# A change to a kernel

A Trainium2 kernel in raw Bass for eight cores. Each change is traced through the code before it is run; then its result is given, and at the end why.

## The inputs

The reference program's inputs, by name, type and shape, before any split over the cores:

~~~text
x: float32 [128, 64, 512]
cond_2048: float32 [128, 512]
L0_cond_coupling: float32 [512, 512]
L0_cond_bias: float32 [512]
L1_cond_W_emb: float32 [512, 1024]
L1_cond_b_emb: float32 [1024]
L1_cond_g_norm: float32 [512]
L1_cond_W_qkv: float32 [512, 1536]
L1_cond_g_q: float32 [32]
L1_cond_g_k: float32 [32]
L1_cond_W_out: float32 [512, 512]
~~~

## The kernel

This version passes the check below. Parts that the changes do not touch are left out, as marked.

~~~python
from contextlib import ExitStack
import numpy as np
import concourse.bass as bass
from concourse import mybir
F32 = mybir.dt.float32
F32R = mybir.dt.float32r
F16 = mybir.dt.float16
I32 = mybir.dt.int32
ALU = mybir.AluOpType
ACT = mybir.ActivationFunctionType
AX = mybir.AxisListType
CORES = 8
# ... lines 13 to 15 left out
STAGES = 4
# ... lines 17 to 19 left out
    half = 0.5 * DT
# ... lines 21 to 34 left out
def fhn_attention_program():
    B, T, N = 16, 64, 512
    C = N // P
    CB = C * B
    HALF = CB // 2
# ... lines 40 to 43 left out
    TT = P // B
    TILES = T // TT
    PAIRS = B * T // P
    INST = T * STAGES
    SLOTS = TT * STAGES
# ... lines 49 to 51 left out
    assert TT * B == P and 2 * T == P and C * P == N and G == C
    STEP, BASE, PNEXT = rk4_weights()
    Q1, Q2, Q3, Q4, PP, DR = range(6)
    STEP_IN = [STEP[3], STEP[0], STEP[1], STEP[2]]
    GAIN = [[float(BASE[s][i] * STEP_IN[i] / STEP[s]) for i in range(4)] for s in range(4)]
    PGAIN = [float(BASE[s][PP] / STEP[s]) for s in range(4)]
    QTOP = [float(PNEXT[i] * STEP_IN[i]) for i in range(4)]
    PTOP = float(PNEXT[PP])
    FACTORS = STEP_IN + [(h ** 3 / 3.0) ** 0.5 for h in STEP_IN] + [CLAMP / STEP_IN[0], -CLAMP / STEP_IN[0], CLAMP - P_SHIFT, -CLAMP - P_SHIFT]
    SQ_LIMIT = STEP_IN[0] * CLAMP ** 2 / 3.0
    assert all(abs(BASE[s][DR] / STEP[s] - 1.0) < 1e-12 for s in range(4)) and abs(PNEXT[DR]) < 1e-15
    for s in range(4):
        GAIN[s][s] += STEP_IN[s]
    assert PGAIN[0] == -1.0
    nc = bass.Bass("TRN2", target_bir_lowering=False)
    def dram_in(name, shape):
        return nc.dram_tensor(name, shape, F32, kind="ExternalInput").ap()
    x_T = dram_in("x_T", (P, T, C, B))
    cond_T = dram_in("cond_T", (P, C, B))
    coup_T = dram_in("coup_T", (P, C, N))
    bias_c = dram_in("bias_c", (P, C))
    b_emb_c = dram_in("b_emb_c", (P, 2 * C))
    g_norm_c = dram_in("g_norm_c", (P, C))
    w_emb = dram_in("w_emb", (P, C, 2 * N))
    w_qkv = dram_in("w_qkv", (P, C, 3 * N))
    w_out = dram_in("w_out", (P, C, N))
    g_q = dram_in("g_q", (D,))
    g_k = dram_in("g_k", (D,))
    out = nc.dram_tensor("out", (B, T, N), F32, kind="ExternalOutput").ap()
    x1_scratch = nc.dram_tensor("x1_scratch", (B, T, N), F32, kind="Internal").ap()
    v_scratch = nc.dram_tensor("v_scratch", (B, 2, T, N), F32, kind="Internal").ap()
    with ExitStack() as ctx:
        def sb(name, shape, dt=F32):
            return ctx.enter_context(nc.sbuf_tensor(name, shape, dt))
# ... lines 86 to 92 stand in the diff
        q1, p_sum, own0 = (ps_own_use[:, k, :] for k in range(3))
        base = ps_own_use[:, 3:3 + STAGES, :]
        def ps_chunk(chunk):
            return psum[:, 2 * (chunk // 2), (chunk % 2) * B:(chunk % 2 + 1) * B]
        ps_tile = [psum[:, 4 if tile == TILES - 1 else 6, :] for tile in range(TILES)]
        ps_sumsq = [a[:, 0:1] for a in ps_tile]
        ps_qkv = [psum[:, 5 + n, :] for n in range(3)]
        ps_shift, ps_gain = (psum[:, 5 + n, 0:CB].rearrange("p (c b) -> p c b", b=B) for n in range(2))
        ps_O, ps_oT, ps_Y = [psum[:, 0, :], psum[:, 6, :]], psum[:, 1, :], psum[:, 7, :]
        ps_S = psum[:, 2:4, :].rearrange("p a n -> p (a n)")
        ps_PT = psum[:, 4:6, :].rearrange("p a n -> p (a n)")
        ident = sb("ident", [P, P])
        ident_16 = sb("ident_16", [P, P], F16)
        ones = sb("ones", [P, P])
        minus_half = sb("minus_half", [P, 1])
        coup_f32 = sb("coup_f32", [P, C, N])
        coup_hi = sb("coup_hi", [P, C, N], F16)
        coup_lo = sb("coup_lo", [P, C, N], F16)
        coup_max = sb("coup_max", [P, C + 1])
        first_tanh = sb("first_tanh", [P, 1])
        bias_col = sb("bias_col", [P, C])
        bias_s = sb("bias_s", [P, C])
        b_emb_col = sb("b_emb_col", [P, 2 * C])
        g_norm_col = sb("g_norm_col", [P, C])
        gq_col = sb("gq_col", [P, 1])
        gk_col = sb("gk_col", [P, 1])
        gqk_col = sb("gqk_col", [P, 1])
# ... lines 120 to 127 left out
        scale = sb("scale", [P, 1])
        unscale = sb("unscale", [P, 1])
        factors = sb("factors", [P, 2 * STAGES + 4])
        scaled_factors = sb("scaled_factors", [P, 2 * STAGES + 4])
        q_scale, sq_scale = scaled_factors[:, 0:STAGES], scaled_factors[:, STAGES:2 * STAGES]
        q_limit, p_limit = scaled_factors[:, 2 * STAGES:2 * STAGES + 2], scaled_factors[:, 2 * STAGES + 2:2 * STAGES + 4]
        x_all = sb("x_all", [P, T, CB])
        cond_sb = sb("cond_sb", [P, C, B])
        q_first = sb("q_first", [P, CB])
        stage_out = [sb(f"stage_out{s}", [P, CB]) for s in range(STAGES)]
        tanh_step = [sb(f"tanh_step{k}", [P, CB]) for k in range(2)]
        tanh_f32 = [sb(f"tanh_f32{k}", [P, CB]) for k in range(2)]
        tanh_first = sb("tanh_first", [P, C, B], F16)
        tanh_moved = sb("tanh_moved", [P, C, B], F16)
        tanh_delta = sb("tanh_delta", [P, C, B], F16)
# ... lines 143 to 145 left out
        p_part = sb("p_part", [P, STAGES, CB])
        pd_part = sb("pd_part", [P, STAGES, CB])
# ... lines 148 to 151 left out
        known = [sb(f"known{k}", [P, CB]) for k in range(2)]
        gs = sb("gs", [P, C, B])
        shift = sb("shift", [P, C, B])
        x1_tile = [sb(f"x1_tile{k}", [P, C, B, TT]) for k in range(2)]
# ... lines 156 to 169 left out
        KT = staged[:, 0:G * B * T].rearrange(all_tokens, b=B, t=T)
        QT_parts = [staged[:, G * B * T:3 * G * B * T // 2].rearrange(all_tokens, b=B, t=T),
                    coup_f32[:, :, :].rearrange("p c n -> p (c n)").rearrange(all_tokens, b=B, t=T)]
# ... lines 173 to 206 left out
        input_ready, tanh_f32_ready, tanh_first_ready, delta_ready, coupled = (
            sem(n) for n in ("input_ready", "tanh_f32_ready", "tanh_first_ready", "delta_ready", "coupled"))
        moved_ready, moved_used, ident_16_ready = (sem(n) for n in ("moved_ready", "moved_used", "ident_16_ready"))
        sq_ready, own_ready, base_ready, known_ready = (
            sem(n) for n in ("sq_ready", "own_ready", "base_ready", "known_ready"))
# ... lines 212 to 236 left out
        def tanh_of(n):
            return tanh_f32[n % 2] if n % STAGES else tanh_step[n // STAGES % 2]
        def stage_in(n):
            return q_first if n == 0 else stage_out[(n - 1) % STAGES]
        LAST = TILES - 1
# ... lines 242 to 249 left out
        def to_steps(a):
            return a.unsqueeze(2).to_broadcast([P, B, TT])
# ... lines 252 to 274 left out
        def _(sp):
# ... lines 276 to 278 left out
            def load_x(k):
                steps = slice(k * T // XCH, (k + 1) * T // XCH)
# ... lines 281 to 292 left out
            for tile in range(TILES):
                steps = slice(tile * TT, (tile + 1) * TT)
# ... lines 295 to 325 left out
        def _(pe):
# ... lines 327 to 348 left out
            def sum_squares(tile, chunks):
                if tile:
                    pe.wait_ge(x1_row_ready, 2 * tile)
                for c in chunks:
# ... lines 353 to 371 left out
            def project(run, lo, hi):
                tile = run - 1
                for j in range(lo // 2, (hi + 1) // 2):
# ... lines 375 to 379 left out
                    first = part == (1 if tile == LAST else 0)
                    if first and r < C:
                        pe.wait_ge(xg_hi_ready, C * run + c + 1)
                    if first and r >= 2 * C:
# ... lines 384 to 393 left out
                                pe.wait_ge(KT_ready, 2 * tile)
                        else:
                            pe.wait_ge(v_scaled, 2 * tile)
                    if run == 0 and r == C:
                        pe.wait_ge(wqkv_lo_ready, PART_PIECES * (part + 1))
                    mm = pe.matmul(ps_qkv[part][:, n0:n1], a[:, c, :], w[:, c, part * N + n0:part * N + n1],
                                   start=(r == 0 and n0 == 0), stop=(r == PRODUCTS - 1 and n1 == N), skip_group_check=True)
                    if r == PRODUCTS - 1 and n1 == N:
                        mm.then_inc(qkv_done, 1)
            def couple(n):
                first, second = range(2), range(2, C)
                def products(w, x, ks, chunks, after=None, anew=False):
                    for k in ks:
                        for chunk in chunks:
                            mm = pe.matmul(ps_chunk(chunk), w[:, k, chunk * P:(chunk + 1) * P], x[:, k, :],
                                           start=(anew and k == 0 and chunk % 2 == 0), stop=(k == C - 1), skip_group_check=True)
                            if after and k == ks[0] and chunk == chunks[0]:
                                mm._wait_ge(*after)
                    return mm
                def sum_issued(x, anew=False):
                    pe.matmul(ps_issued, ident_16[:, :], x[:, :, :].rearrange("p c b -> p (c b)"), start=anew, stop=True, skip_group_check=True)
                if n == 0:
                    pe.wait_ge(tanh_first_ready, 1)
                    pe.wait_ge(coup_hi_ready, C)
                    products(coup_hi, tanh_first, range(C), range(C), anew=True)
                    pe.wait_ge(ident_16_ready, 1)
                    sum_issued(tanh_first, anew=True)
# ... lines 421 to 434 stand in the diff
            pe.wait_ge(ident_ready, 1)
            for n in range(INST):
                couple(n)
                background(n)
            for slot in range(INST, INST + LASTS):
                background(slot)
            project(LAST + 1, 2 * PRODUCTS, 2 * (PRODUCTS + C))
            pe.wait_ge(x1_row_ready, 2 * LAST)
            pe.wait_ge(x1_sq_summed, 1)
            pe.matmul(ps_sumsq[LAST], x1_sq_sum[:, :], ones[:, 0:1], start=True, stop=True).then_inc(sumsq_ready, 1)
            project(LAST + 1, 2 * (PRODUCTS + C), 4 * PRODUCTS)
            project(LAST + 1, 0, 2 * PRODUCTS)
            turn(LAST)
            project(LAST + 1, 4 * PRODUCTS, 6 * PRODUCTS)
            turn_qk(LAST, 1, range(G), ps_qkv[1])
            turn_qk(LAST, 0, range(G // 2), ps_qkv[0])
            pe.wait_ge(KT_ready, 2 * TILES)
            turn_qk(LAST, 0, range(G // 2, G), ps_qkv[1])
            def scores(i):
                pe.wait_ge(QT_ready, 2 * TILES)
                pe.wait_ge(KT_diag_act, i + 1)
                pe.wait_ge(KT_diag_dve, i + 1)
                for g in range(G):
                    if i and g % (G // 2) == 0:
                        pe.wait_ge(shifted_ready, 2 * i - 1 + g // (G // 2))
                    for b in range(2):
                        mm = pe.matmul(ps_S[b * T:(b + 1) * T, g * HG * T:(g + 1) * HG * T],
# ... lines 462 to 472 left out
                if i >= 2:
                    pe.wait_ge(o_ready, i - 1)
                pe.wait_ge(PT_copied, i + 1)
                pe.wait_ge(v_loaded[i % 2], 16 * (i // 2) + 16)
                for hp in range(HP):
                    for b in range(2):
                        mm = pe.matmul(ps_O[i % 2][b * T:(b + 1) * T, hp * 2 * D:(hp + 1) * 2 * D],
                                       PT[:, hp, b * T:(b + 1) * T], v_in[i % 2][:, b, hp * 2 * D:(hp + 1) * 2 * D],
                                       start=True, stop=True)
                mm.then_inc(O_ready, 1)
            def transpose_o(i):
                pe.wait_ge(o_ready, i + 1)
                if i:
                    pe.wait_ge(oT_lo_ready, i)
                for c in range(C):
                    mm = pe.transpose(ps_oT[:, c * P:(c + 1) * P], o_row[:, c * P:(c + 1) * P], ident[:, :])
                mm.then_inc(oT_ready, 1)
            def project_out(i, groups):
                for j in groups:
                    a, w = ((oT_hi, wout_hi), (oT_hi, wout_lo), (oT_lo, wout_hi))[j]
                    if j == 0:
                        if i:
                            pe.wait_ge(Y_copied, i)
                        pe.wait_ge(oT_hi_ready, i + 1)
                    if j == 2:
                        pe.wait_ge(oT_lo_ready, i + 1)
                    for c in range(C):
# ... lines 500 to 506 stand in the diff
            pe.wait_ge(v_row_ready, 2 * TILES)
            pe.wait_ge(x1_row_ready, 2 * TILES)
            transpose_probs(0)
            pe.wait_ge(wout_lo_ready, len(OUT_PIECES))
            for i in range(PAIRS):
                attend(i)
                if i:
                    project_out(i - 1, (0, 1, 2))
                if i + 1 < PAIRS:
                    transpose_probs(i + 1)
                if i + 2 < PAIRS:
                    scores(i + 2)
                transpose_o(i)
            project_out(PAIRS - 1, (0, 1, 2))
        @block.scalar
        def _(act):
            to_q = [act.alloc_register(f"to_q{s}") for s in range(STAGES)]
            to_sq = [act.alloc_register(f"to_sq{s}") for s in range(STAGES)]
            def background(slot):
                if WQKV_AT <= slot < WQKV_AT + len(QKV_PIECES):
                    c, j = QKV_PIECES[slot - WQKV_AT]
                    cols = slice(j * PIECE, (j + 1) * PIECE)
                    if slot == WQKV_AT:
                        act.wait_ge(wqkv_in, 16)
                    act.activation(wqkv_hi[:, c, cols], wqkv_f32[:, c, cols], ACT.Copy).then_inc(wqkv_hi_ready, 1)
                if WOUT_AT <= slot < WOUT_AT + len(OUT_PIECES):
                    c, j = OUT_PIECES[slot - WOUT_AT]
                    cols = slice(j * PIECE, (j + 1) * PIECE)
# ... lines 535 to 546 left out
                for tile, i in at(slot):
# ... lines 548 to 562 left out
                    for j in (j for j in range(4) if QK_COPY_AT[j] == i):
# ... lines 564 to 568 left out
                        act.activation(qk_row[:, j * PIECE:(j + 1) * PIECE], ps_qkv[part][:, half * PIECE:(half + 1) * PIECE],
                                       ACT.Copy, scale=rms_col[:, 0:1]).then_inc(qk_scaled, 1)
                    if i in V_COPY_AT:
# ... lines 572 to 576 left out
                        act.activation(one_in_two(v_row[:, e, :], e), one_in_two(ps_qkv[2], e),
                                       ACT.Copy, scale=rms_col[:, 0:1]).then_inc(v_scaled, 1)
# ... lines 579 to 584 left out
            def keep_qk(tile, part, bank, halves=range(2)):
                steps = slice(tile * TT, (tile + 1) * TT)
# ... lines 587 to 589 left out
                    act.wait_ge(wqkv_lo_ready, len(QKV_PIECES))
                for k in halves:
                    turned = bank[:, k * PIECE:(k + 1) * PIECE].rearrange("p (g b t) -> p g b t", g=G // 2, t=TT)
                    for g in range(G // 2):
                        if part == 0:
                            o = act.activation(QT_parts[k][:, g, :, steps], turned[:, g, :, :], ACT.Copy, scale=gqk_col[:, 0:1])
                        else:
                            o = act.activation(KT[:, k * G // 2 + g, :, steps], turned[:, g, :, :], ACT.Copy)
                    o.then_inc((QT_ready, KT_ready)[part], 1)
            def split_xg(tile, c):
                act.wait_ge(xg_ready, C * tile + c + 1)
                if tile:
                    act.wait_ge(qkv_done, 3 * tile)
                act.activation(xg_hi[(tile + 1) % 2][:, c, :], xg[:, c, :], ACT.Copy).then_inc(xg_hi_ready, 1)
            def copy_x1_row(tile, half):
                cols = slice(half * PIECE, (half + 1) * PIECE)
                act.wait_ge(x1_turned, tile + 1)
                if tile:
                    act.wait_ge(x1_stored, 16 * tile)
                act.activation(x1_row[:, cols], ps_tile[tile][:, cols], ACT.Copy).then_inc(x1_row_ready, 1)
            def split_p(t):
                act.wait_ge(p_ready, t + 1)
                for s in range(1, STAGES):
                    act.activation(p_part[:, s, :], p_state[:, :], ACT.Copy, scale=PGAIN[s]).then_inc(p_part_ready, 1)
            def start_p(t):
                act.activation(p_first[:, :], p_state[:, :], ACT.Copy, scale=PTOP).then_inc(p_sum_first, 1)
            def tanh(n):
# ... lines 617 to 626 stand in the diff
            act.dma_start(bias_col[:, :], bias_c).then_inc(cols_in, 16)
            act.wait_ge(half_ready, 1)
            act.activation(first_tanh[:, :], minus_half[:, :], ACT.Tanh)
            act.wait_ge(scalars_ready, 1)
            for n in range(INST):
                t, s = divmod(n, STAGES)
                if t == 0:
                    act.reg_load(to_q[s], q_scale[0:1, s:s + 1].bitcast(I32))
                    act.reg_load(to_sq[s], sq_scale[0:1, s:s + 1].bitcast(I32))
                tanh(n)
                if n == 0:
                    for c in range(C // 2):
                        act.activation(coup_hi[:, c, :], coup_f32[:, c, :], ACT.Copy, scale=scale[:, 0:1]).then_inc(coup_hi_ready, 1)
                act.activation(ps_sq, stage_in(n)[:, :], ACT.Square, scale=to_sq[s]).then_inc(sq_ready, 1)
                if s == 0:
                    split_p(t)
                    start_p(t)
                background(n)
            def spread_KT(i):
                if i == 0:
                    act.wait_ge(zeros_ready, 3)
                    act.wait_ge(KT_ready, 2 * TILES)
                if i >= 2:
                    act.wait_ge(S_ready, 2 * i - 2)
                for h in range(HG // 2):
                    r = slice(h * D, (h + 1) * D)
                    o = act.activation(KT_diag[i % 2][r, :, :, h, :], KT[r, :, 2 * i:2 * i + 2, :], ACT.Copy)
# ... lines 654 to 659 left out
            for slot in range(INST, INST + LASTS):
# ... lines 661 to 673 left out
            def exp(i):
# ... lines 675 to 677 left out
                for half in range(2):
                    h = slice(half * HP, (half + 1) * HP)
# ... lines 680 to 709 left out
        def _(dve):
            stt = dve.scalar_tensor_tensor
            def mean_square(tile):
# ... lines 713 to 715 left out
                dve.tensor_scalar(mean_sq[:, :], ps_sumsq[tile], 1.0 / N, EPS, ALU.mult, ALU.add).then_inc(mean_ready, 1)
            def sum_heads(tile, j):
                heads = slice(j * HEADS // 2, (j + 1) * HEADS // 2)
# ... lines 719 to 721 left out
                dve.tensor_reduce(head_sum[:, heads], qk_sq[:, j % 2, :].rearrange("p (h d) -> p h d", d=D), AX.X, ALU.add).then_inc(qk_sum_ready, 1)
# ... lines 723 to 732 left out
            def norm_heads(part):
                row = qk_row[:, part * N:(part + 1) * N].rearrange("p (h d) -> p h d", d=D)
                dve.wait_ge(head_rms_ready, 4 * LAST + 2 * (1 - part) + 2)
                dve.tensor_tensor(row, row, head_rms[:, part * HEADS:(part + 1) * HEADS].unsqueeze(2).to_broadcast([P, HEADS, D]),
                                  ALU.mult).then_inc(qk_normed, 2)
            def spread_KT(i):
# ... lines 739 to 743 left out
                for h in range(HG // 2, HG):
                    r = slice(h * D, (h + 1) * D)
                    o = dve.tensor_copy(KT_diag[i % 2][r, :, :, h, :], KT[r, :, 2 * i:2 * i + 2, :])
                o.then_inc(KT_diag_dve, 1)
            def last_tile():
                dve.wait_ge(xg_lo_ready, C * TILES)
                for c in range(C):
                    dve.wait_ge(x1_ready, T)
                    dve.tensor_tensor(by_step(xg[:, c, :]), by_step(x1_flat(LAST)[:, c, :]), to_steps(gs[:, c, :]),
                                      ALU.mult).then_inc(xg_ready, 1)
                dve.wait_ge(x1_sq_ready, C * TILES)
                dve.tensor_reduce(x1_sq_sum[:, :], x1_sq[:, :, :].rearrange("p c n -> p n c"), AX.X, ALU.add).then_inc(x1_sq_summed, 1)
                for c in range(C):
                    dve.wait_ge(xg_hi_ready, C * TILES + c + 1)
                    dve.tensor_tensor(xg_lo[TILES % 2][:, c, :], xg[:, c, :], xg_hi[TILES % 2][:, c, :].bitcast(F32),
                                      ALU.subtract).then_inc(xg_lo_ready, 1)
# ... lines 760 to 763 left out
                for k, part in enumerate((1, 0)):
                    cols = slice(part * N, (part + 1) * N)
                    heads = slice(part * HEADS, (part + 1) * HEADS)
                    dve.wait_ge(qkv_done, 3 * TILES + k + 1)
                    stt(qk_row[:, cols], ps_qkv[part], rms_col[:, 0:1], shift_rows[:, cols], ALU.mult, ALU.add).then_inc(qk_row_ready, 2)
                    dve.wait_ge(head_eps_ready, 4 * LAST)
                    dve.wait_ge(qk_sq_ready, 4 * LAST + 2 * k + 2)
                    dve.tensor_reduce(head_sum[:, heads], qk_sq[:, :, :].rearrange("p k (h d) -> p (k h) d", d=D), AX.X, ALU.add).then_inc(qk_sum_ready, 2)
                norm_heads(1)
                for e in range(2):
                    dve.wait_ge(qkv_done, 3 * TILES + 3)
                    dve.wait_ge(v_stored, 32 * LAST)
                    stt(one_in_two(v_row[:, e, :], e), one_in_two(ps_qkv[2], e), rms_col[:, 0:1],
                        one_in_two(shift_rows[:, 2 * N:3 * N], e), ALU.mult, ALU.add).then_inc(v_row_ready, 1)
                spread_KT(0)
                norm_heads(0)
                dve.wait_ge(qk_turned, 2 * TILES)
                dve.wait_ge(gqk_ready, 1)
                for g in range(G // 2, G):
                    o = dve.tensor_scalar(QT_parts[1][:, g - G // 2, :, LAST * TT:T],
                                          ps_qkv[1][:, g * P:(g + 1) * P].rearrange("p (b t) -> p b t", t=TT),
                                          gqk_col[:, 0:1], None, ALU.mult)
                o.then_inc(QT_ready, 1)
            def scale_and_shift(step):
                cols = lambda a: a.unsqueeze(2).to_broadcast([P, C, B])
                if step == 0:
                    dve.wait_ge(emb_cols_in, 32)
                    dve.wait_ge(emb_done, C)
                    dve.tensor_tensor(shift[:, :, :], ps_shift, cols(b_emb_col[:, C:2 * C]), ALU.add).then_inc(emb_ready, 1)
                elif step == 1:
                    dve.wait_ge(emb_done, 2 * C)
                    dve.tensor_tensor(gs[:, :, :], ps_gain, cols(b_emb_col[:, 0:C]), ALU.add).then_inc(emb_step, 1)
                else:
                    dve.wait_ge(emb_step, 1)
                    stt(gs[:, :, :], gs[:, :, :], 1.0, cols(g_norm_col[:, :]), ALU.add, ALU.mult).then_inc(emb_ready, 1)
            def head_gains(step):
                if step == 0:
                    dve.wait_ge(gcols_in, 16 * 2 * HG)
                    dve.tensor_tensor(gqk_col[:, :], gq_col[:, :], gk_col[:, :], ALU.mult).then_inc(gqk_step, 1)
# ... lines 803 to 818 stand in the diff
                    dve.wait_ge(x1_turned, tile - 1)
                    dve.wait_ge(x1_sq_ready, C * (tile - 1))
                    dve.wait_ge(xg_ready, C * (tile - 1))
                stt(x1_tile[tile % 2][:, :, :, k], q1[:, :].rearrange("p (c b) -> p c b", b=B), q_scale[:, 0:1],
                    x_all[:, t, :].rearrange("p (c b) -> p c b", b=B), ALU.mult, ALU.add)._wait_ge(q1_ready, t + 2).then_inc(x1_ready, 1)
            def add_to(dst, src, weight, other):
                return stt(dst, src, weight, other, ALU.mult, ALU.add)
            def add_to_p(t, s):
                if s == 0:
# ... lines 828 to 846 stand in the diff
            def find_known(n):
                dve.wait_ge(base_ready, n + 1)
                dve.tensor_tensor(known[n % 2][:, :], base[:, n % STAGES, :], own[:, :],
                                  ALU.subtract)._wait_ge(own_ready, n + 1).then_inc(known_ready, 1)
            def clip_p(t):
                dve.tensor_scalar(p_state[:, :], p_sum[:, :], p_limit[:, 0:1], p_limit[:, 1:2], ALU.min,
                                  ALU.max)._wait_ge(p_sum_step, STAGES * (t + 1)).then_inc(p_ready, 1)
            def stage0(t):
                n = STAGES * t
                if t:
# ... lines 857 to 867 stand in the diff
                add_to(base0[:, :], q1[:, :], GAIN[0][0], pd_part[:, 0, :])._wait_ge(pd_ready, 2 * t + 1).then_inc(base_ready, 1)
                dve.wait_ge(q1_copied, t + 1)
                stt(own0[:, :], ps_sq, SQ_LIMIT, q1_copy[:, :], ALU.min, ALU.mult)._wait_ge(sq_ready, n + 1).then_inc(own_ready, 1)
                dve.wait_ge(base_ready, n + 1)
                dve.tensor_tensor(known[n % 2][:, :], base0[:, :], own0[:, :], ALU.subtract)._wait_ge(own_ready, n + 1).then_inc(known_ready, 1)
            def stage1(t):
                n = STAGES * t + 1
# ... lines 875 to 882 stand in the diff
                find_known(n)
# ... lines 884 to 907 stand in the diff
                clip_p(t)
            def find_scale():
                for c in range(C):
                    dve.wait_ge(coup_in[c], 16)
                    dve.tensor_reduce(coup_max[:, c:c + 1], coup_f32[:, c, :], AX.X, ALU.max, apply_absolute_value=True).then_inc(max_ready1, 1)
                dve.wait_ge(max_ready1, C)
                dve.tensor_reduce(coup_max[:, C:C + 1], coup_max[:, 0:C], AX.X, ALU.max).then_inc(max_ready1, 1)
                dve.wait_ge(max_spread, 1)
                steps = [0]
                def then(instruction):
                    instruction.then_inc(scale_step, 1)
                    steps[0] += 1
                    dve.wait_ge(scale_step, steps[0])
                one = 1 << 23
                bits = lambda a: a[:, :].bitcast(I32)
                then(dve.tensor_scalar(bits(exponent), psum[:, 7, 0:1].bitcast(I32), 0xFF * one, None, ALU.bitwise_and))
                then(dve.tensor_scalar(bits(exponent), bits(exponent), float((127 - 30) * one), float((127 + 50) * one), ALU.max, ALU.min))
                dve.tensor_scalar(bits(unscale), bits(exponent), float(-14 * one), None, ALU.add).then_inc(scale_ready, 1)
                dve.tensor_scalar(bits(scale), bits(exponent), -1.0, float((127 + 14 + 127) * one), ALU.mult, ALU.add).then_inc(scale_ready, 1)
# ... lines 927 to 933 stand in the diff
                for c in range(C // 2, C):
                    dve.tensor_scalar(coup_hi[:, c, :], coup_f32[:, c, :], scale[:, 0:1], None, ALU.mult).then_inc(coup_hi_ready, 1)
                dve.tensor_scalar(q1[:, :], flat, scale[:, 0:1], 1.0 / STEP_IN[0], ALU.mult, ALU.mult).then_inc(q1_ready, 1)
                dve.tensor_scalar(q1_copy[:, :], flat, scale[:, 0:1], 1.0 / STEP_IN[0], ALU.mult, ALU.mult).then_inc(q1_copied, 1)
            def split_coupling():
                for c in range(C):
                    if c == 0:
                        dve.wait_ge(coup_hi_ready, C)
                    stt(coup_lo[:, c, :], coup_f32[:, c, :], scale[:, 0:1], coup_hi[:, c, :], ALU.mult, ALU.subtract).then_inc(coup_lo_ready, 1)
# ... lines 943 to 950 stand in the diff
                background(slot)
            last_tile()
            S = ps_S.rearrange("p (h k) -> p h k", k=T)
            halves = [slice(half * HP, (half + 1) * HP) for half in range(2)]
            def row_max(i, half):
                h = halves[half]
                dve.wait_ge(S_ready, 2 * i + half + 1)
                dve.tensor_reduce(neg_max[:, h], S[:, h, :], AX.X, ALU.max, negate=True).then_inc(max_ready, 1)
            def take_max(i, half):
                h = halves[half]
                dve.wait_ge(max_ready, 2 * i + half + 1)
                dve.tensor_tensor(shifted[:, h, :], S[:, h, :], neg_max[:, h].unsqueeze(2).to_broadcast([P, HP, T]),
                                  ALU.add).then_inc(shifted_ready, 1)
            def sum_probs(i, half):
                h = halves[half]
                dve.wait_ge(probs_ready, 2 * i + half + 1)
                dve.tensor_reduce(row_sum[:, h], probs[:, h, :], AX.X, ALU.add).then_inc(sum_ready, 1)
            def invert_sum(i):
                dve.wait_ge(sum_ready, 2 * i + 2)
                dve.reciprocal(row_rcp[i % 2][:, :], row_sum[:, :]).then_inc(rcp_ready, 1)
            def norm_o(i):
                dve.wait_ge(rcp_ready, i + 1)
                dve.wait_ge(O_ready, i + 1)
                if i:
                    dve.wait_ge(resid_ready, i)
                    dve.wait_ge(oT_ready, i)
                dve.tensor_tensor(o_row.rearrange("p (h d) -> p h d", d=D), ps_O[i % 2].rearrange("p (h d) -> p h d", d=D),
                                  row_rcp[i % 2][:, :].unsqueeze(2).to_broadcast([P, HEADS, D]), ALU.mult).then_inc(o_ready, 1)
            def split_oT(i):
                dve.wait_ge(oT_hi_ready, i + 1)
                flat = "p c n -> p (c n)"
                dve.tensor_tensor(oT_lo[:, :, :].rearrange(flat), ps_oT, oT_hi[:, :, :].bitcast(F32).rearrange(flat),
                                  ALU.subtract).then_inc(oT_lo_ready, 1)
# ... lines 984 to 997 left out
                sum_probs(1, half)
            invert_sum(1)
            for i in range(PAIRS):
                norm_o(i)
                if i + 3 < PAIRS:
                    spread_KT(i + 3)
                if i + 2 < PAIRS:
                    for half in range(2):
                        row_max(i + 2, half)
                    for half in range(2):
                        take_max(i + 2, half)
                split_oT(i)
                if i + 2 < PAIRS:
                    for half in range(2):
                        sum_probs(i + 2, half)
                    invert_sum(i + 2)
        @block.gpsimd
        def _(pool):
            def make_drive(t):
                x_wait(pool, t)
                pool.tensor_scalar(x_scaled[:, :], x_all[:, t, :], scale[:, 0:1], None, ALU.mult).then_inc(x_scaled_ready, 1)
                pool.wait_ge(x_scaled_ready, t + 1)
                pool.tensor_tensor(drive[:, :].rearrange("p (c b) -> p c b", b=B), x_scaled[:, :].rearrange("p (c b) -> p c b", b=B),
                                   bias_s[:, :].unsqueeze(2).to_broadcast([P, C, B]), ALU.add).then_inc(drive_ready, 1)
            def add_drive0(t):
                pool.wait_ge(drive_ready, t + 1)
# ... lines 1024 to 1030 stand in the diff
                                   tanh_step[(t - 1) % 2][:, :], ALU.subtract).then_inc(moved_ready, 1)
            def add_drive(t):
                pool.wait_ge(p_part_ready, 3 * t + 3)
                pool.tensor_tensor(pd_part[:, 1:STAGES, :], p_part[:, 1:STAGES, :],
                                   drive[:, :].unsqueeze(1).to_broadcast([P, STAGES - 1, CB]), ALU.add).then_inc(pd_ready, 1)
            def head_roots(done, first, heads, pieces):
                h = slice(first, first + heads)
                pool.wait_ge(qk_sum_ready, done + pieces)
                pool.tensor_scalar(head_eps[:, h], head_sum[:, h], D * EPS, None, ALU.add).then_inc(head_eps_ready, pieces)
                pool.wait_ge(head_eps_ready, done + pieces)
                if done >= 4:
                    pool.wait_ge(qk_normed, done - 4 + pieces)
                pool.tensor_tensor(head_rms[:, h], head_eps[:, h], minus_half[:, 0:1].to_broadcast([P, heads]), ALU.pow).then_inc(head_rms_ready, pieces)
            def norm_heads(tile, j):
                row = qk_row[:, j * PIECE:(j + 1) * PIECE].rearrange("p (h d) -> p h d", d=D)
                pool.wait_ge(head_rms_ready, 4 * tile + j + 1)
                pool.wait_ge(qk_sq_ready, 4 * tile + j + 1)
                pool.tensor_tensor(row, row, head_rms[:, j * HEADS // 2:(j + 1) * HEADS // 2].unsqueeze(2).to_broadcast([P, HEADS // 2, D]),
                                   ALU.mult).then_inc(qk_normed, 1)
            def root(tile):
                if tile == 0:
                    pool.wait_ge(half_ready, 1)
                else:
                    pool.wait_ge(v_scaled, 2 * tile)
                pool.wait_ge(mean_ready, tile + 1)
                pool.tensor_tensor(rms_col[:, :], mean_sq[:, :], minus_half[:, :], ALU.pow).then_inc(rms_col_ready, 1)
            def background(slot):
                for hi, lo, f32, pieces, slots, hi_ready, lo_ready in (
                        (wqkv_hi, wqkv_lo, wqkv_f32, QKV_PIECES, WQKV_LO_AT, wqkv_hi_ready, wqkv_lo_ready),
                        (wout_hi, wout_lo, wout_f32, OUT_PIECES, WOUT_LO_AT, wout_hi_ready, wout_lo_ready)):
                    for k in (k for k in range(len(pieces)) if slots[k] == slot):
                        c, j = pieces[k]
                        cols = slice(j * PIECE, (j + 1) * PIECE)
                        pool.wait_ge(hi_ready, k + 1)
                        pool.tensor_tensor(lo[:, c, cols], f32[:, c, cols], hi[:, c, cols].bitcast(F32), ALU.subtract).then_inc(lo_ready, 1)
                for c in (c for c in range(C) if SHIFT_LO_AT[c] == slot):
                    pool.wait_ge(xg_hi_ready, c + 1)
                    pool.tensor_tensor(by_step(xg_lo[0][:, c, :]), to_steps(shift[:, c, :]), by_step(xg_hi[0][:, c, :].bitcast(F32)),
                                       ALU.subtract).then_inc(xg_lo_ready, 1)
# ... lines 1070 to 1075 left out
                for tile, i in at(slot):
                    for c in (c for c in range(C) if XG_AT[c] == i):
# ... lines 1078 to 1082 left out
                        pool.tensor_tensor(by_step(xg[:, c, :]), by_step(x1_flat(tile)[:, c, :]), to_steps(gs[:, c, :]),
                                           ALU.mult).then_inc(xg_ready, 1)
                    if i == RMS_AT:
                        root(tile)
                    for c in (c for c in range(C) if LO_AT[c] == i):
                        pool.wait_ge(xg_hi_ready, C * (tile + 1) + c + 1)
                        k = (tile + 1) % 2
                        pool.tensor_tensor(xg_lo[k][:, c, :], xg[:, c, :], xg_hi[k][:, c, :].bitcast(F32), ALU.subtract).then_inc(xg_lo_ready, 1)
                    for j in (j for j in range(4) if QK_ADD_AT[j] == i):
                        cols = slice(j * PIECE, (j + 1) * PIECE)
                        pool.wait_ge(qk_scaled, len(QK_COPY_AT) * tile + j + 1)
                        pool.wait_ge(shift_rows_ready, 4)
                        pool.tensor_tensor(qk_row[:, cols], qk_row[:, cols], shift_rows[:, cols], ALU.add).then_inc(qk_row_ready, 1)
# ... lines 1096 to 1100 left out
                    for e in (e for e in range(2) if V_ADD_AT[e] == i):
# ... lines 1102 to 1104 left out
                        pool.tensor_tensor(row, row, one_in_two(shift_rows[:, 2 * N:3 * N], e), ALU.add).then_inc(v_row_ready, 1)
            def start():
                pool.wait_ge(factors_ready, len(FACTORS))
                pool.wait_ge(scale_ready, 1)
                pool.tensor_scalar(scaled_factors[:, 0:2 * STAGES], factors[:, 0:2 * STAGES], unscale[:, 0:1], None,
                                   ALU.mult).then_inc(scalars_ready, 1)
                pool.wait_ge(scale_ready, 2)
                pool.tensor_scalar(scaled_factors[:, 2 * STAGES:], factors[:, 2 * STAGES:], scale[:, 0:1], None,
                                   ALU.mult).then_inc(scalars_ready, 1)
# ... lines 1114 to 1128 left out
            for n in range(INST):
                t, s = divmod(n, STAGES)
# ... lines 1131 to 1139 left out
            for slot in range(INST, INST + LASTS):
# ... lines 1141 to 1144 left out
            def residual(i):
# ... lines 1146 to 1149 left out
                pool.tensor_tensor(resid[i % 2][:, :], o_row, x1_in[i % 2][:, :], ALU.add).then_inc(resid_ready, 1)
            def add_y(i):
# ... lines 1152 to 1155 left out
                pool.tensor_tensor(y_row[i % 2], resid[i % 2][:, :], y_copy, ALU.add).then_inc(y_ready, 1)
# ... lines 1157 to 1162 left out
def kernel(x, cond_2048, L0_cond_coupling, L0_cond_bias, L1_cond_W_emb, L1_cond_b_emb, L1_cond_g_norm,
# ... lines 1164 to 1177 left out
    for core in range(CORES):
        own = slice(core * b, (core + 1) * b)
# ... lines 1180 to 1186 left out
~~~

## The check

Each version is built for the chip and then run in the instruction-level simulator with its race detector on. The run must end, and the outputs must be finite and agree with the reference within bounds. A version can fail by a data race, a semaphore race, a deadlock, NaN or inf, wrong values, a read of memory that it has not written, or a refusal by the build. The simulator fills memory that was never written with NaN and refuses most reads of bytes that still belong to an earlier tile.

## Change 1, to the kernel above

~~~diff
--- before.py
+++ after.py
@@ -86,7 +86,7 @@
         def sem(name):
             return ctx.enter_context(nc.semaphore(name))
         psum = ctx.enter_context(nc.psum_tensor("psum", [P, 8, 512], F32))
-        ps_couple = [psum[:, 2 * h, 0:HALF] for h in range(2)]
+        ps_couple = psum[:, 0:4, 0:HALF].rearrange("p (h two) x -> p h two x", two=2)[:, :, 0, :]
         ps_issued = psum[:, 4, 0:CB]
         ps_sq = psum[:, 3, 0:CB]
         ps_own_use = psum[:, 1, :].rearrange("p (k x) -> p k x", x=CB)
@@ -421,14 +421,12 @@
                     for k in range(C):
                         pe.wait_ge(coup_lo_ready, k + 1)
                         products(coup_lo, tanh_first, [k], range(C))
-                pe.wait_ge(input_ready, 2 * n + 2)
+                pe.wait_ge(input_ready, n + 1)
                 if n % STAGES == MOVED_STAGE and n > STAGES:
                     products(coup_lo, tanh_moved, range(C), range(C), after=(moved_ready, n // STAGES)).then_inc(moved_used, 1)
-                products(coup_hi, tanh_delta, first, first, after=(delta_ready, 2 * n + 1))
-                products(coup_hi, tanh_delta, first, second, after=(delta_ready, 2 * n + 2))
-                products(coup_hi, tanh_delta, second, first).then_inc(coupled, 1)
+                products(coup_hi, tanh_delta, range(C), first, after=(delta_ready, n + 1))
+                products(coup_hi, tanh_delta, range(C), second).then_inc(coupled, 1)
                 sum_issued(tanh_delta)
-                products(coup_hi, tanh_delta, second, second).then_inc(coupled, 1)
             pe.wait_ge(ones_ready, 1)
             pe.wait_ge(max_ready1, C + 1)
             pe.matmul(psum[:, 7, 0:1], ones[:, :], coup_max[:, C:C + 1], start=True, stop=True).then_inc(max_spread, 1)
@@ -500,7 +498,7 @@
                         mm = pe.matmul(ps_Y, a[:, c, :], w[:, c, :], start=(j == 0 and c == 0), stop=(j == 2 and c == C - 1))
                     if j == 2:
                         mm.then_inc(Y_ready, 1)
-            pe.wait_ge(input_ready, 2 * INST + 2)
+            pe.wait_ge(input_ready, INST + 1)
             scores(0)
             scores(1)
             pe.wait_ge(KT_ready, 2 * TILES)
@@ -617,10 +615,8 @@
                 t, s = divmod(n, STAGES)
                 if s == 0 and t >= 2:
                     act.wait_ge(moved_ready, t - 1)
-                for h in range(2):
-                    half = slice(h * HALF, (h + 1) * HALF)
-                    act.wait_ge(input_ready, 2 * n + h + 1)
-                    act.activation(tanh_of(n)[:, half], stage_in(n)[:, half], ACT.Tanh, scale=to_q[s]).then_inc(tanh_f32_ready, 1)
+                act.wait_ge(input_ready, n + 1)
+                act.activation(tanh_of(n)[:, :], stage_in(n)[:, :], ACT.Tanh, scale=to_q[s]).then_inc(tanh_f32_ready, 1)
             for c in range(1, C, 2):
                 act.dma_start(coup_f32[:, c, :], coup_T[:, c, :]).then_inc(coup_in[c], 16)
             act.dma_start(cond_sb[:, :, :], cond_T).then_inc(cond_in, 16)
@@ -803,16 +799,15 @@
                 else:
                     dve.wait_ge(gqk_step, 1)
                     dve.tensor_scalar(gqk_col[:, :], gqk_col[:, :], float(D) * float(D) ** -0.5, None, ALU.mult).then_inc(gqk_ready, 1)
-            def gather(n, h):
-                half = slice(h * HALF, (h + 1) * HALF)
-                if h == 0:
-                    dve.wait_ge(known_ready, n + 1)
-                dve.tensor_tensor(stage_out[n % STAGES][:, half], ps_couple[h], known[n % 2][:, half],
-                                  ALU.add)._wait_ge(coupled, 2 * n + h + 1).then_inc(input_ready, 1)
+            def gather(n):
+                dve.wait_ge(known_ready, n + 1)
+                by_half = lambda a: a.rearrange("p (h x) -> p h x", h=2)
+                dve.tensor_tensor(by_half(stage_out[n % STAGES][:, :]), ps_couple, by_half(known[n % 2][:, :]),
+                                  ALU.add)._wait_ge(coupled, n + 1).then_inc(input_ready, 1)
             def clip_q(t, to=None):
                 dst, done = (q1, q1_ready) if to is None else to
                 dve.tensor_scalar(dst[:, :], stage_out[STAGES - 1][:, :], q_limit[:, 0:1], q_limit[:, 1:2], ALU.min,
-                                  ALU.max)._wait_ge(input_ready, 2 * STAGES * t + 2).then_inc(done, 1)
+                                  ALU.max)._wait_ge(input_ready, STAGES * t + 1).then_inc(done, 1)
             def add_x1(t):
                 tile, k = divmod(t, TT)
                 if k == 0 and tile >= 2:
@@ -828,19 +823,17 @@
                     dve.wait_ge(q1_ready, t + 1)
                     add_to(p_sum[:, :], q1[:, :], QTOP[0], p_first[:, :])._wait_ge(p_sum_first, t + 1).then_inc(p_sum_step, 1)
                 else:
-                    dve.wait_ge(input_ready, 2 * (STAGES * t + s) + 2)
+                    dve.wait_ge(input_ready, STAGES * t + s + 1)
                     add_to(p_sum[:, :], stage_out[s - 1][:, :], QTOP[s],
                            p_sum[:, :])._wait_ge(p_sum_step, STAGES * t + s).then_inc(p_sum_step, 1)
-            def tanh_change(n, h):
-                chunks, half = slice(2 * h, 2 * h + 2), slice(h * HALF, (h + 1) * HALF)
-                by_chunk = lambda a: a.rearrange("p (c b) -> p c b", b=B)
+            def tanh_change(n):
                 if n == 0:
                     dve.wait_ge(tanh_first_ready, 1)
-                    issued = tanh_first[:, chunks, :]
+                    issued = tanh_first[:, :, :].rearrange("p c b -> p (c b)")
                 else:
-                    issued = by_chunk(ps_issued[:, half])
-                dve.tensor_tensor(tanh_delta[:, chunks, :], by_chunk(tanh_of(n)[:, half]), issued,
-                                  ALU.subtract)._wait_ge(tanh_f32_ready, 2 * n + h + 1).then_inc(delta_ready, 1)
+                    issued = ps_issued
+                dve.tensor_tensor(tanh_delta[:, :, :].rearrange("p c b -> p (c b)"), tanh_of(n)[:, :], issued,
+                                  ALU.subtract)._wait_ge(tanh_f32_ready, n + 1).then_inc(delta_ready, 1)
             def find_own(n):
                 stt(own[:, :], ps_sq, -GAIN[n % STAGES][n % STAGES], stage_in(n)[:, :], ALU.add,
                     ALU.mult)._wait_ge(sq_ready, n + 1).then_inc(own_ready, 1)
@@ -857,11 +850,10 @@
                     clip_q(t)
                     clip_q(t, (q1_copy, q1_copied))
                 else:
-                    dve.wait_ge(tanh_f32_ready, 2)
+                    dve.wait_ge(tanh_f32_ready, 1)
                     dve.tensor_copy(tanh_first[:, :, :].rearrange("p c b -> p (c b)"), tanh_of(0)[:, :]).then_inc(tanh_first_ready, 1)
                 background(n)
-                tanh_change(n, 0)
-                tanh_change(n, 1)
+                tanh_change(n)
                 if t == 0:
                     split_coupling()
                 dve.wait_ge(q1_ready, t + 1)
@@ -875,8 +867,7 @@
                 if t:
                     add_x1(t - 1)
                 background(n)
-                tanh_change(n, 0)
-                tanh_change(n, 1)
+                tanh_change(n)
                 find_own(n)
                 add_to(base[:, 1, :], q1[:, :], GAIN[1][0], pd_part[:, 1, :])._wait_ge(pd_ready, 2 * t + 2).then_inc(base_ready, 1)
                 add_to_p(t, 0)
@@ -884,24 +875,22 @@
                 add_to(base[:, 2, :], q1[:, :], GAIN[2][0], pd_part[:, 2, :]).then_inc(base2_step, 1)
             def stage2(t):
                 n = STAGES * t + 2
-                dve.wait_ge(input_ready, 2 * n)
+                dve.wait_ge(input_ready, n)
                 add_to(base[:, 2, :], stage_out[0][:, :], GAIN[2][1], base[:, 2, :])._wait_ge(base2_step, t + 1).then_inc(base_ready, 1)
                 add_to_p(t, 1)
                 background(n)
-                tanh_change(n, 0)
-                tanh_change(n, 1)
+                tanh_change(n)
                 find_own(n)
                 add_to(base[:, 3, :], q1[:, :], GAIN[3][0], pd_part[:, 3, :]).then_inc(base3_step, 1)
                 find_known(n)
                 add_to(base[:, 3, :], stage_out[0][:, :], GAIN[3][1], base[:, 3, :])._wait_ge(base3_step, 2 * t + 1).then_inc(base3_step, 1)
             def stage3(t):
                 n = STAGES * t + 3
-                dve.wait_ge(input_ready, 2 * n)
+                dve.wait_ge(input_ready, n)
                 add_to(base[:, 3, :], stage_out[1][:, :], GAIN[3][2], base[:, 3, :])._wait_ge(base3_step, 2 * t + 2).then_inc(base_ready, 1)
                 add_to_p(t, 2)
                 background(n)
-                tanh_change(n, 0)
-                tanh_change(n, 1)
+                tanh_change(n)
                 find_own(n)
                 add_to_p(t, 3)
                 find_known(n)
@@ -927,7 +916,7 @@
                 dve.wait_ge(cond_in, 16)
                 flat = cond_sb[:, :, :].rearrange("p c b -> p (c b)")
                 dve.wait_ge(scale_ready, 2)
-                dve.tensor_scalar(q_first[:, :], flat, scale[:, 0:1], 1.0 / STEP_IN[0], ALU.mult, ALU.mult).then_inc(input_ready, 2)
+                dve.tensor_scalar(q_first[:, :], flat, scale[:, 0:1], 1.0 / STEP_IN[0], ALU.mult, ALU.mult).then_inc(input_ready, 1)
                 dve.wait_ge(cols_in, 16)
                 dve.tensor_scalar(bias_s[:, :], bias_col[:, :], -P_SHIFT, scale[:, 0:1], ALU.add, ALU.mult).then_inc(bias_ready, 1)
                 dve.tensor_scalar(p_state[:, :], flat, -P_SHIFT, scale[:, 0:1], ALU.add, ALU.mult).then_inc(p_ready, 1)
@@ -943,8 +932,7 @@
             find_scale()
             for n in range(INST):
                 (stage0, stage1, stage2, stage3)[n % STAGES](n // STAGES)
-                gather(n, 0)
-                gather(n, 1)
+                gather(n)
             clip_q(T)
             add_x1(T - 1)
             for slot in range(INST, INST + LASTS):
@@ -1024,7 +1012,7 @@
                 pool.wait_ge(p_ready, t + 1)
                 pool.tensor_tensor(pd_part[:, 0, :], drive[:, :], p_state[:, :], ALU.subtract).then_inc(pd_ready, 1)
             def find_moved(t):
-                pool.wait_ge(tanh_f32_ready, 2 * STAGES * t + 2)
+                pool.wait_ge(tanh_f32_ready, STAGES * t + 1)
                 if t >= 2:
                     pool.wait_ge(moved_used, t - 1)
                 pool.tensor_tensor(tanh_moved[:, :, :].rearrange("p c b -> p (c b)"), tanh_step[t % 2][:, :],
~~~

### Trace

1. The diff in order, without judgement.
 - `ps_couple`: a list of two bank slices (banks 0 and 2) becomes one view of shape [P, 2, HALF].
 - `couple(n)`: waits on `input_ready` n+1 and `delta_ready` n+1. The products run as `first`, then `second`, with a single `coupled` increment, and `sum_issued` now comes last.
 - PE before `scores(0)`: `input_ready` INST+1.
 - ACT `tanh`: one ACTIVATE over 64 columns, one `tanh_f32_ready`.
 - DVE `gather`, `clip_q`, `add_to_p`, `tanh_change`, stages 0 to 3: one step per n instead of two, with renumbered waits.
 - `find_scale`: `q_first` gives `input_ready` 1.
 - DVE main loop: one `gather(n)`.
 - Pool `find_moved`: `tanh_f32_ready` STAGES*t+1.

2. Shape of `ps_couple`. With P=128 and N=512, C=4, CB=64, HALF=32. `psum[:, 0:4, 0:HALF]` is [128, 4, 32]; `(h two)` with two=2 and index 0 keeps banks 0 and 2. `ps_chunk` puts chunks 0,1 in bank 0 and chunks 2,3 in bank 2, columns 0 to 31. `by_half` of a [P, 64] operand gives [P, 2, 32], so half 0 meets bank 0 and half 1 meets bank 2. Only one input of the gather is PSUM (`known` is an SBUF tensor). The view does not touch bank 1 (`ps_own_use`) or bank 3 (`ps_sq`). It is legal and maps correctly.

3. `input_ready` counts. `q_first` makes it 1, and `gather(n)` makes it n+2. `tanh(0)` waits for 1, `tanh(1)` for 2 (after `gather(0)`), and `tanh(255)` for 256 (after `gather(254)`). With T=64, INST is 256; the final total is 257, which equals the PE wait `INST + 1`. These agree.

4. The other readers of that count. `clip_q(t)` waits for 4t+1, which `gather(4t-1)` supplies, the writer of `stage_out[3]`; `clip_q(64)` waits for 257. `stage2` waits for 4t+2, given by `gather(4t)`, the writer of `stage_out[0]`. `stage3` waits for 4t+3, given by `gather(4t+1)`, the writer of `stage_out[1]`. `add_to_p(t, s)` waits for 4t+s+1, given by `gather(4t+s-1)`, the writer of `stage_out[s-1]`. Every row is covered.

5. `tanh_f32_ready`: one per n, so `tanh(n)` leaves n+1. `tanh_change(n)` waits for n+1, stage 0 at t=0 waits for 1, and `find_moved(t)` waits for 4t+1, which is `tanh(4t)`, the writer of `tanh_step[t % 2]`. All match.

6. `delta_ready` and the products. `after` attaches to the matmul with k==0 and chunk 0, so the first `coup_hi` product waits for n+1 and the rest follow in the PE queue. `tanh_change(n)` writes all four chunks in one instruction, so the count covers `second` as well. Accumulation into banks 0 and 2 does not use a start flag here. Closed.

7. Could the PE write banks 0 and 2 while `gather(n-1)` reads them? `pe.wait_ge(input_ready, n + 1)` is met by the increment of `gather(n-1)`, ahead of any product of n. In the other direction, `gather(n)` waits for `coupled` n+1, on the last matmul of `second`. By the Trainium skill's TensorE page matmuls complete in program order, so the earlier products have landed too. Closed both ways.

8. Who orders `ps_issued` (bank 4)? The writer is `sum_issued(tanh_delta)`; the reader is `tanh_change(n+1)` through `issued = ps_issued`. Before the diff `sum_issued` stood between the two `coupled` increments, and `gather(n, 1)` waited for the second one. So anything behind that gather, the next tanh included, was behind `sum_issued`.

9. The same chain after the diff, with n=1. The PE finishes `products(..., second)` and raises `coupled` to 2. The next PE instruction, `sum_issued(tanh_delta)`, adds delta 1 into bank 4 and carries no increment. DVE: `gather(1)` waits for `coupled` 2 and raises `input_ready` to 3. ACT: `tanh(2)` waits for 3 and raises `tanh_f32_ready` to 3. DVE: `stage2(0)` runs its base update, `add_to_p`, `background(2)`, then `tanh_change(2)`, whose one attached wait is `tanh_f32_ready` 3. It reads bank 4. No link of this chain starts at or after `sum_issued(1)`: the increment that starts it belongs to the matmul before. In-order completion says what is done before a signalling matmul, not what is done after it.

10. Does another path close it? `pe.wait_ge(input_ready, n + 1)` in the next `couple` holds the PE, not the DVE. `moved_used` is incremented by a PE product in a later `couple`, behind an earlier `sum_issued`, but it is waited on by Pool, in `find_moved`, and only from t=2. PE `background(n)` may signal DVE's background in some slots; those lines are left out. A path there would have to exist in every one of 255 trips, from an increment behind `sum_issued(n)` to DVE ahead of `tanh_change(n+1)`. The printed per-trip handshake contains none.

11. The same gap touches SBUF. `tanh_change(n+1)` writes `tanh_delta`, which `sum_issued(n)` streams as its moving operand. The old second `coupled` covered that read; now nothing printed does. So the pair has a write-to-read gap in bank 4 and a read-to-write gap in `tanh_delta`.

12. Would timing hide it? The gather, tanh and their semaphores usually outlast one 64-column matmul, so values would likely come out right. That is timing, not an order, and the check has a race detector. The PSUM page also warns that a TensorE write and a VectorE read on one bank and quadrant must be guarded by semaphore.

13. Remaining places. Trip 0 of `tanh_change` reads `tanh_first`, guarded by `tanh_first_ready`. The `coupled` increments come from PE alone, so its counts are unambiguous. No printed wait exceeds its supply, so no deadlock shows. No buffer grows.

14. Forecast: the renumbered counts hold, but moving `sum_issued` behind the sole `coupled` increment leaves its write of `ps_issued` and its read of `tanh_delta` unordered with the next `tanh_change`. A data race between PE and DVE should be reported first, in the early trips; wrong values are a less likely effect of the same gap.

Verdict before the run: it fails with a data race (chance of passing: 7 in 100).

### Result

The version failed with a data race.

~~~text
PsumBankConflict: PSUM bank conflict (core 0): DVE READ(psum) and the earlier PE WRITE(psum) both use PSUM bank 4, partitions 0-31, and nothing orders them: the earlier instruction is PE instruction #51 and engine DVE is only synchronized with PE instructions through #50.
Prior Instruction I-217 :  PE Matmult out=[dt.float32@psum_set+2048:[[4096, 128], [1, 64]]] in=[dt.float16@tanh_delta_set:[[64, 128], [1, 64]], dt.float16@ident_16_set:[[128, 128], [1, 128]]] start_tensor_calc=False stop_tensor_calc=True tile_size=(128, 128) tile_position=(0, 0) 
Current Instruction I-9045 : DVE TensorTensor wait:S[tanh_f32_ready]>=2 out=[dt.float16@tanh_delta_set:[[64, 128], [1, 64]]] in=[dt.float32@tanh_f321_set:[[64, 128], [1, 64]], dt.float32@psum_set+2048:[[4096, 128], [1, 64]]] op=AluOpType.subtract  update:S[delta_ready]++1
~~~

## Trying a fix

Step 9 found it, and step 11 its `tanh_delta` side. I-217, PE #51, is `sum_issued(tanh_delta)`, writing bank 4; #50 carries the sole `coupled` increment. I-9045 is `tanh_change(1)`, waiting `tanh_f32_ready` 2. The identity matmul must precede that increment, which then covers its write and its read.

~~~diff
--- before.py
+++ after.py
@@ -426,6 +426,6 @@
                     products(coup_lo, tanh_moved, range(C), range(C), after=(moved_ready, n // STAGES)).then_inc(moved_used, 1)
                 products(coup_hi, tanh_delta, range(C), first, after=(delta_ready, n + 1))
+                sum_issued(tanh_delta)
                 products(coup_hi, tanh_delta, range(C), second).then_inc(coupled, 1)
-                sum_issued(tanh_delta)
             pe.wait_ge(ones_ready, 1)
             pe.wait_ge(max_ready1, C + 1)
~~~

`coupled` n+1 now comes from a matmul behind `sum_issued`, so `gather(n)`, `tanh(n+1)` and `tanh_change(n+1)` follow its bank 4 write and its `tanh_delta` read. The delta wait on the first product still precedes it. No count, start flag or space total changes, and the product sums keep their order within each bank. The remaining risk is a second fault in the merged gather or in a left-out reader of a renumbered semaphore; it looks small. Chance of passing: 91 in 100.

The patched version passed the check.

The run confirms that the moved line clears the reported race and that no other fault shows; the patched version was not run on a chip. The patch cures the fault. It gives up letting `gather(n)` start before the identity matmul. "must precede that increment" is too strong: `sum_issued(tanh_delta)` could stay last and carry the `coupled` increment itself.

## Why change 1 failed

The deciding rule is that in-order completion (the Trainium skill's TensorE page) covers what stands before the signalling matmul, and PSUM is guarded by bank and quadrant (its PSUM page). Before the change the second `coupled` increment followed `sum_issued`, and `gather(n, 1)` waited for it. After the change nothing enforces the order on a chip either; an overlap raises `PSUM_COLLISION` with wrong reads. Whether latency would usually hide it is not run.

The trace in hindsight. Steps 8 and 9 decided it. One clause of step 8 is false: in the kernel before the change the first half of `tanh(n+1)` waited for `input_ready` 2n+3, which `gather(n, 0)` gave, so that half was not behind `gather(n, 1)` or `sum_issued`. The old order came from DVE's own queue, where `gather(n, 1)` waited for `coupled` 2n+2 ahead of `tanh_change(n + 1, 0)`. Step 9 does not rest on that clause. Its example is n=1; the message shows the same chain one trip earlier. Step 10 left PE `background(n)` open because its lines are left out; the message settles that for the reported pair. The `tanh_delta` gap of step 11 lies between the same two instructions, so the patched version closes it too, by the moved line; the message reports only the bank.

To carry over. When several semaphore increments on the TensorE queue are merged into one, check that every matmul whose output or operand another engine touches with no other wait to order it stands at or before the matmul that carries the increment; in-order completion covers only that matmul and those before it.
